# Reordered DLRM tower pipeline: one-hot products moved to the gram PSUM banks, semaphores merged, and the MLP layers' waits made finer

A Trainium2 kernel in raw Bass, reviewed for correctness before it was run.

## The reference

~~~python
import numpy as np
import jax
import jax.numpy as jnp
def _softmax(x, axis=-1):
    return jax.nn.softmax(x, axis=axis)
def _gelu(x):
    return jax.nn.gelu(x, approximate=True)
def _silu(x):
    return jax.nn.silu(x)
def _sigmoid(x):
    return jax.nn.sigmoid(x)
def _layernorm(x, axis=-1, eps=1e-05):
    m = jnp.mean(x, axis=axis, keepdims=True)
    v = jnp.var(x, axis=axis, keepdims=True)
    return (x - m) / jnp.sqrt(v + eps)
def _scatter_add(tgt, idx, src, axis=0):
    return tgt.at[idx].add(src)
def _segment_sum(src, seg, n):
    return jax.ops.segment_sum(src, seg, n)
kernel_name = 'mk_dlrm_tower_d1_rec_r8_a03df4'
def setup_inputs(seed: int=0):
    np.random.seed(seed)
    _w = jnp.asarray
    def _rec_inputs():
        import jax
        import jax.numpy as jnp
        _tk = jax.random.key(seed)
        ids = jnp.stack([jax.random.randint(jax.random.fold_in(_tk, 200 + f), (512,), 0, v, jnp.int32) for f, v in enumerate([125000, 1000, 12500, 12500, 1250, 12500, 1250, 1000, 1000, 1000, 1000, 1000, 12500, 1000, 1000, 1000, 1250, 12500, 1000, 1250, 1250, 1250, 12500, 12500, 12500, 1000])], axis=1)
        tbl_0 = 0.05 * jax.random.normal(jax.random.fold_in(_tk, 500 + 0), (125000, 128), jnp.float32)
        tbl_1 = 0.05 * jax.random.normal(jax.random.fold_in(_tk, 500 + 1), (1000, 128), jnp.float32)
        tbl_2 = 0.05 * jax.random.normal(jax.random.fold_in(_tk, 500 + 2), (12500, 128), jnp.float32)
        tbl_3 = 0.05 * jax.random.normal(jax.random.fold_in(_tk, 500 + 3), (12500, 128), jnp.float32)
        tbl_4 = 0.05 * jax.random.normal(jax.random.fold_in(_tk, 500 + 4), (1250, 128), jnp.float32)
        tbl_5 = 0.05 * jax.random.normal(jax.random.fold_in(_tk, 500 + 5), (12500, 128), jnp.float32)
        tbl_6 = 0.05 * jax.random.normal(jax.random.fold_in(_tk, 500 + 6), (1250, 128), jnp.float32)
        tbl_7 = 0.05 * jax.random.normal(jax.random.fold_in(_tk, 500 + 7), (1000, 128), jnp.float32)
        tbl_8 = 0.05 * jax.random.normal(jax.random.fold_in(_tk, 500 + 8), (1000, 128), jnp.float32)
        tbl_9 = 0.05 * jax.random.normal(jax.random.fold_in(_tk, 500 + 9), (1000, 128), jnp.float32)
        tbl_10 = 0.05 * jax.random.normal(jax.random.fold_in(_tk, 500 + 10), (1000, 128), jnp.float32)
        tbl_11 = 0.05 * jax.random.normal(jax.random.fold_in(_tk, 500 + 11), (1000, 128), jnp.float32)
        tbl_12 = 0.05 * jax.random.normal(jax.random.fold_in(_tk, 500 + 12), (12500, 128), jnp.float32)
        tbl_13 = 0.05 * jax.random.normal(jax.random.fold_in(_tk, 500 + 13), (1000, 128), jnp.float32)
        tbl_14 = 0.05 * jax.random.normal(jax.random.fold_in(_tk, 500 + 14), (1000, 128), jnp.float32)
        tbl_15 = 0.05 * jax.random.normal(jax.random.fold_in(_tk, 500 + 15), (1000, 128), jnp.float32)
        tbl_16 = 0.05 * jax.random.normal(jax.random.fold_in(_tk, 500 + 16), (1250, 128), jnp.float32)
        tbl_17 = 0.05 * jax.random.normal(jax.random.fold_in(_tk, 500 + 17), (12500, 128), jnp.float32)
        tbl_18 = 0.05 * jax.random.normal(jax.random.fold_in(_tk, 500 + 18), (1000, 128), jnp.float32)
        tbl_19 = 0.05 * jax.random.normal(jax.random.fold_in(_tk, 500 + 19), (1250, 128), jnp.float32)
        tbl_20 = 0.05 * jax.random.normal(jax.random.fold_in(_tk, 500 + 20), (1250, 128), jnp.float32)
        tbl_21 = 0.05 * jax.random.normal(jax.random.fold_in(_tk, 500 + 21), (1250, 128), jnp.float32)
        tbl_22 = 0.05 * jax.random.normal(jax.random.fold_in(_tk, 500 + 22), (12500, 128), jnp.float32)
        tbl_23 = 0.05 * jax.random.normal(jax.random.fold_in(_tk, 500 + 23), (12500, 128), jnp.float32)
        tbl_24 = 0.05 * jax.random.normal(jax.random.fold_in(_tk, 500 + 24), (12500, 128), jnp.float32)
        tbl_25 = 0.05 * jax.random.normal(jax.random.fold_in(_tk, 500 + 25), (1000, 128), jnp.float32)
        _rk = jax.random.fold_in(_tk, 7)
        r_dense_features = -0.000520686 + 1.00062 * jax.random.normal(jax.random.fold_in(_rk, 101), (512, 128), jnp.float32)
        W_top1 = 0.0405887 * jax.random.normal(jax.random.fold_in(_tk, 801), (607, 512), jnp.float32)
        W_top2 = 0.0441942 * jax.random.normal(jax.random.fold_in(_tk, 802), (512, 256), jnp.float32)
        W_top3 = 0.0625 * jax.random.normal(jax.random.fold_in(_tk, 803), (256, 1), jnp.float32)
        b_top1 = jnp.zeros((512,), jnp.float32)
        b_top2 = jnp.zeros((256,), jnp.float32)
        return (r_dense_features, ids, tbl_0, tbl_1, tbl_2, tbl_3, tbl_4, tbl_5, tbl_6, tbl_7, tbl_8, tbl_9, tbl_10, tbl_11, tbl_12, tbl_13, tbl_14, tbl_15, tbl_16, tbl_17, tbl_18, tbl_19, tbl_20, tbl_21, tbl_22, tbl_23, tbl_24, tbl_25, W_top1, b_top1, W_top2, b_top2, W_top3)
    r_dense_features, ids, tbl_0, tbl_1, tbl_2, tbl_3, tbl_4, tbl_5, tbl_6, tbl_7, tbl_8, tbl_9, tbl_10, tbl_11, tbl_12, tbl_13, tbl_14, tbl_15, tbl_16, tbl_17, tbl_18, tbl_19, tbl_20, tbl_21, tbl_22, tbl_23, tbl_24, tbl_25, W_top1, b_top1, W_top2, b_top2, W_top3 = _rec_inputs()
    def _L0_rec_setup():
        import jax, jax.numpy as jnp
        import numpy as np
        F = 26
        N = F + 1
        _TRIU_I, _TRIU_J = np.triu_indices(N, k=1)
        key = jax.random.key(seed)
        k1, k2 = jax.random.split(key)
        B, D = (2048, 128)
        dense_features = jax.random.normal(k1, (B, D), dtype=jnp.float32)
        sparse_features = jax.random.normal(k2, (B, F, D), dtype=jnp.float32)
        return {'dense_features': dense_features, 'sparse_features': sparse_features}
    _L0_rec_all = _L0_rec_setup()
    _L0_rec_in = {k: v for k, v in _L0_rec_all.items() if k in ()}
    del _L0_rec_all
    return {'r_dense_features': r_dense_features, 'ids': ids, 'tbl_0': tbl_0, 'tbl_1': tbl_1, 'tbl_2': tbl_2, 'tbl_3': tbl_3, 'tbl_4': tbl_4, 'tbl_5': tbl_5, 'tbl_6': tbl_6, 'tbl_7': tbl_7, 'tbl_8': tbl_8, 'tbl_9': tbl_9, 'tbl_10': tbl_10, 'tbl_11': tbl_11, 'tbl_12': tbl_12, 'tbl_13': tbl_13, 'tbl_14': tbl_14, 'tbl_15': tbl_15, 'tbl_16': tbl_16, 'tbl_17': tbl_17, 'tbl_18': tbl_18, 'tbl_19': tbl_19, 'tbl_20': tbl_20, 'tbl_21': tbl_21, 'tbl_22': tbl_22, 'tbl_23': tbl_23, 'tbl_24': tbl_24, 'tbl_25': tbl_25, 'W_top1': W_top1, 'b_top1': b_top1, 'W_top2': W_top2, 'b_top2': b_top2, 'W_top3': W_top3}
def reference(r_dense_features, ids, tbl_0, tbl_1, tbl_2, tbl_3, tbl_4, tbl_5, tbl_6, tbl_7, tbl_8, tbl_9, tbl_10, tbl_11, tbl_12, tbl_13, tbl_14, tbl_15, tbl_16, tbl_17, tbl_18, tbl_19, tbl_20, tbl_21, tbl_22, tbl_23, tbl_24, tbl_25, W_top1, b_top1, W_top2, b_top2, W_top3):
    import jax
    import jax.numpy as jnp
    def _L0_rec_ref(dense_features, sparse_features):
        import jax, jax.numpy as jnp
        import numpy as np
        F = 26
        N = F + 1
        _TRIU_I, _TRIU_J = np.triu_indices(N, k=1)
        combined = jnp.concatenate([dense_features[:, None, :], sparse_features], axis=1)
        interactions = jnp.einsum('bnd,bmd->bnm', combined, combined)
        interactions_flat = interactions[:, _TRIU_I, _TRIU_J]
        return jnp.concatenate([dense_features, interactions_flat], axis=1)
    e = jnp.stack([tbl_0[ids[:, 0]], tbl_1[ids[:, 1]], tbl_2[ids[:, 2]], tbl_3[ids[:, 3]], tbl_4[ids[:, 4]], tbl_5[ids[:, 5]], tbl_6[ids[:, 6]], tbl_7[ids[:, 7]], tbl_8[ids[:, 8]], tbl_9[ids[:, 9]], tbl_10[ids[:, 10]], tbl_11[ids[:, 11]], tbl_12[ids[:, 12]], tbl_13[ids[:, 13]], tbl_14[ids[:, 14]], tbl_15[ids[:, 15]], tbl_16[ids[:, 16]], tbl_17[ids[:, 17]], tbl_18[ids[:, 18]], tbl_19[ids[:, 19]], tbl_20[ids[:, 20]], tbl_21[ids[:, 21]], tbl_22[ids[:, 22]], tbl_23[ids[:, 23]], tbl_24[ids[:, 24]], tbl_25[ids[:, 25]]], axis=1)
    z = _L0_rec_ref(r_dense_features, e)
    z = z.reshape(z.shape[0], -1)
    h = jnp.concatenate([z, r_dense_features], axis=1)
    h = jnp.maximum(h @ W_top1 + b_top1, 0.0)
    h = jnp.maximum(h @ W_top2 + b_top2, 0.0)
    y = h @ W_top3
    return y
_drawn_inputs = setup_inputs
def setup_inputs(seed=0):
    import zlib
    import numpy as np
    out = dict(_drawn_inputs(seed))
    spreads = {'b_top1': (0.0, 0.1), 'b_top2': (0.0, 0.1)}
    factors = {}
    for name, (base, spread) in spreads.items():
        noise = np.random.default_rng([zlib.crc32(name.encode()), seed]).standard_normal(out[name].shape)
        drawn = base * np.exp(spread * noise) if base else spread * noise
        out[name] = jnp.asarray(drawn.astype(out[name].dtype))
    for name, factor in factors.items():
        out[name] = (out[name] * factor).astype(out[name].dtype)
    return out
~~~

## The kernel before

This version passed the check below.

~~~python
from contextlib import ExitStack
import concourse.bass as bass
from concourse import mybir
ALU = mybir.AluOpType
ACT = mybir.ActivationFunctionType
F32 = mybir.dt.float32
F32R = mybir.dt.float32r
I32 = mybir.dt.int32
P = 128
QUAD = 32
TABLES = 26
FEATURES = TABLES + 1
H1, H2 = 512, 256
M1, M2 = H1 // P, H2 // P
ONEHOT = [1, 7, 8, 9, 10, 11, 13, 14]
GATHERED = [f for f in range(TABLES) if f not in ONEHOT]
SLOTS = [0] + [f + 1 for f in GATHERED] + [f + 1 for f in ONEHOT] + [0]
DENSE_AGAIN = FEATURES
FIRST_ONEHOT = 1 + len(GATHERED)
PER_GROUP = 4
GROUPS = -(-len(GATHERED) // PER_GROUP)
RING = 8
TBL_P = 125
TBL_RING = 3
VEC_RING = 8
ACT_EVERY = 4
ACT_RING = 4
COUPLES = TABLES // 2
CHUNKS = -(-COUPLES // 4)
BLOCK = 4
PART = 8
PARTS = P // (PART * BLOCK)
def pair_row(a, b):
    i, j = min(a, b), max(a, b)
    return P + i * FEATURES - i * (i + 1) // 2 + j - i - 1
def takes_second(slot, u):
    if slot == 0 or slot == DENSE_AGAIN:
        return slot == DENSE_AGAIN
    v, second = divmod(slot - 1, 2)
    return bool(second) if v > u else not second
def pe_order(tiles):
    order = [("dense", 0, 0)]
    groups = [("group", t, g) for t in range(tiles) for g in range(GROUPS)]
    def take(n):
        for _ in range(min(n, len(groups))):
            order.append(groups.pop(0))
    for h in range(len(ONEHOT)):
        take(1)
        order.append(("onehot", h, 0))
    for t in range(tiles):
        while groups and groups[0][1] <= t:
            take(1)
        for k in range(PARTS):
            order.append(("gram", t, k))
            if t:
                order.append(("l1", t - 1, k))
            if k:
                take(1)
        if t:
            order += [("l2", t - 1, m) for m in range(M2)]
            take(1)
            order.append(("l3", t - 1, 0))
    order += [("l1", tiles - 1, m) for m in range(M1)]
    order += [("l2", tiles - 1, m) for m in range(M2)]
    order.append(("l3", tiles - 1, 0))
    return order
def dlrm_tower_kernel(nc, dense, ids, ids_rows, tables, w_pairs, w_dense, w_top2, columns, second, out):
    B = dense.shape[0]
    TILES = B // P
    NH = len(ONEHOT)
    DEPTH = tables[ONEHOT[0]].shape[0] // TBL_P
    order = pe_order(TILES)
    units = [s for s in order if s[0] in ("dense", "group", "onehot")]
    unit_of = {s: n for n, s in enumerate(units)}
    last_unit = [max([unit_of["group", t, g] for g in range(GROUPS)] +
                     [unit_of["onehot", h, 0] for h in range(NH)]) for t in range(TILES)]
    def by_act(k):
        return k % ACT_EVERY == ACT_EVERY - 1
    act_tiles = [k for k in range(DEPTH) if by_act(k)]
    vec_tiles = [k for k in range(DEPTH) if not by_act(k)]
    def group_tables(g):
        return range(g * PER_GROUP, min((g + 1) * PER_GROUP, len(GATHERED)))
    ctx = ExitStack()
    with ctx:
        def sb(name, shape, dt=F32):
            return ctx.enter_context(nc.sbuf_tensor(name, shape, dt))
        def pb(name, shape, dt=F32):
            return ctx.enter_context(nc.psum_tensor(name, shape, dt))
        def sem(name):
            return ctx.enter_context(nc.semaphore(name))
        feat = sb("feat", [P, B, QUAD])
        dense_rows = sb("dense_rows", [P, TILES, P])
        dense_t = sb("dense_t", [P, B])
        rows = sb("rows", [P, RING, PER_GROUP, P])
        ids_sb = sb("ids_sb", [P, TILES, TABLES], I32)
        ident = sb("ident", [P, P])
        ids_all = sb("ids_all", [P, NH, B], I32)
        row_no_i = sb("row_no_i", [P, DEPTH], I32)
        row_no = sb("row_no", [P, DEPTH])
        minus_row_no = sb("minus_row_no", [P, DEPTH])
        tbl = sb("tbl", [P, TBL_RING, DEPTH, P])
        tbl_hi = sb("tbl_hi", [P, TBL_RING, DEPTH, P], F32R)
        tbl_lo = sb("tbl_lo", [P, TBL_RING, DEPTH, P], F32R)
        vec_onehot = sb("vec_onehot", [P, VEC_RING, B], F32R)
        act_onehot = sb("act_onehot", [P, ACT_RING, B], F32R)
        distance = sb("distance", [P, B])
        w1 = sb("w1", [P, CHUNKS, H1])
        wd2 = sb("wd2", [P, 2, H1])
        wd = wd2[:, 0, :]
        y = wd2[0:1, 1, :]
        w2 = sb("w2", [P, M1, H2])
        columns_sb = sb("columns_sb", [P, M2 + M1 + M2])
        w3, b1, b2 = columns_sb[:, 0:M2], columns_sb[:, M2:M2 + M1], columns_sb[:, M2 + M1:]
        second_sb = sb("second_sb", [P, CHUNKS, PART], I32)
        pairs = sb("pairs", [P, 2, CHUNKS, P])
        h1 = sb("h1", [P, M1, P])
        h2 = sb("h2", [P, M2, P])
        unit_ps = [pb(f"unit_ps{i}", [P, B]) for i in range(2)]
        gram_ps = [pb(f"gram_ps{i}", [P, PART, P]) for i in range(2)]
        mlp_ps = [pb(f"mlp_ps{i}", [P, 4, P]) for i in range(2)]
        rows_landed = [sem(f"rows_landed{r}") for r in range(RING)]
        ids_landed = sem("ids_landed")
        ids_all_landed = [sem(f"ids_all_landed{w}") for w in range(NH // 2)]
        dense_landed = sem("dense_landed")
        tbl_landed = [sem(f"tbl_landed{r}") for r in range(TBL_RING)]
        w1_landed = sem("w1_landed")
        wd_landed = sem("wd_landed")
        w2_landed = sem("w2_landed")
        columns_landed = sem("columns_landed")
        second_landed = sem("second_landed")
        ident_zeroed = sem("ident_zeroed")
        ident_ready = sem("ident_ready")
        iota_ready = sem("iota_ready")
        row_no_ready = sem("row_no_ready")
        pads_zeroed = sem("pads_zeroed")
        pairs_zeroed = sem("pairs_zeroed")
        wd_ready = sem("wd_ready")
        group_read = sem("group_read")
        unit_ready = sem("unit_ready")
        unit_stored = sem("unit_stored")
        tbl_hi_ready = sem("tbl_hi_ready")
        tbl_lo_ready = sem("tbl_lo_ready")
        tbl_used = sem("tbl_used")
        vec_onehot_ready = sem("vec_onehot_ready")
        vec_onehot_used = sem("vec_onehot_used")
        distance_ready = sem("distance_ready")
        act_onehot_ready = sem("act_onehot_ready")
        act_onehot_used = sem("act_onehot_used")
        gram_ready = sem("gram_ready")
        first_stored = sem("first_stored")
        second_stored = sem("second_stored")
        l1_ready = sem("l1_ready")
        h1_stored = sem("h1_stored")
        l2_ready = sem("l2_ready")
        h2_stored = sem("h2_stored")
        l3_ready = sem("l3_ready")
        y_stored = sem("y_stored")
        out_written = sem("out_written")
        block = ctx.enter_context(nc.Block())
        def couple_parts(s, which, part, t):
            lo = s * QUAD + part * PART
            for q in range(4):
                n = len(range(q, COUPLES, 4))
                c0 = s * TABLES + 2 * q + which
                src = gram_ps[part % 2][QUAD * s:QUAD * s + FEATURES + 1, :, c0:c0 + 8 * (n - 1) + 1:8]
                dst = pairs[QUAD * q:QUAD * q + FEATURES + 1, t % 2, 0:n, lo:lo + PART]
                yield dst, src.rearrange("p x c -> p c x"), second_sb[QUAD * q:QUAD * q + FEATURES + 1, 0:n, :]
        @block.sync
        def _(sp):
            def load_table(h):
                if h >= TBL_RING:
                    sp.wait_ge(tbl_lo_ready, h - TBL_RING + 1)
                src = tables[ONEHOT[h]].rearrange("(p k) d -> p k d", k=DEPTH)
                even = TBL_P // 16 * 16
                sp.dma_start(tbl[0:even, h % TBL_RING, :, :], src[0:even]).then_inc(tbl_landed[h % TBL_RING], 16)
                sp.dma_start(tbl[even:TBL_P, h % TBL_RING, :, :], src[even:TBL_P]).then_inc(tbl_landed[h % TBL_RING], 16)
            def load_ids(w):
                sp.dma_start(ids_all[:, 2 * w:2 * w + 2, :],
                             ids_rows[2 * w:2 * w + 2, :].rearrange("(a h) b -> a h b", a=1).broadcast_to((P, 2, B)))\
                    .then_inc(ids_all_landed[w], 16)
            sp.dma_start(ids_sb[:, :, :], ids.rearrange("p (t f) -> p t f", t=TILES)).then_inc(ids_landed, 16)
            load_table(0)
            load_ids(0)
            load_table(1)
            sp.dma_start(dense_rows[:, :, :], dense.rearrange("(t p) d -> p t d", p=P)).then_inc(dense_landed, 16)
            for h in range(2, NH):
                if h % 2 == 0:
                    load_ids(h // 2)
                load_table(h)
            sp.dma_start(second_sb[:, :, :], second.rearrange("p (c x) -> p c x", c=CHUNKS)).then_inc(second_landed, 16)
            sp.dma_start(wd2[:, :, :], w_dense.rearrange("(a p) n -> p a n", p=P)).then_inc(wd_landed, 16)
            sp.dma_start(w1[:, :, :], w_pairs.rearrange("p (c n) -> p c n", n=H1)).then_inc(w1_landed, 16)
            sp.dma_start(w2[:, :, :], w_top2.rearrange("(k p) n -> p k n", p=P)).then_inc(w2_landed, 16)
            sp.dma_start(columns_sb[:, :], columns).then_inc(columns_landed, 16)
            sp.wait_ge(y_stored, TILES)
            sp.dma_start(out.rearrange("(a b) n -> a (b n)", a=1), y[:, :]).then_inc(out_written, 16)
            sp.wait_ge(out_written, 16)
        @block.gpsimd
        def _(pool):
            nc.gpsimd.memset(ident[:, :], 0.0).then_inc(ident_zeroed, 1)
            nc.gpsimd.iota(row_no_i[:, :], [[1, DEPTH]], base=0, channel_multiplier=DEPTH).then_inc(iota_ready, 1)
            pool.wait_ge(ident_zeroed, 1)
            nc.gpsimd.affine_select(out=ident[:, :], in_=ident[:, :], compare_op=ALU.not_equal, fill=1.0,
                                    base=0, pattern=[[-1, P]], channel_multiplier=1).then_inc(ident_ready, 1)
            pool.wait_ge(ids_landed, 16)
            for n in range(TILES * GROUPS):
                t, g = divmod(n, GROUPS)
                if n >= RING:
                    pool.wait_ge(group_read, n - RING + 1)
                for k, i in enumerate(group_tables(g)):
                    f = GATHERED[i]
                    nc.gpsimd.indirect_dma_start(
                        out=rows[:, n % RING, k, :], out_offset=None, in_=tables[f],
                        in_offset=bass.IndirectOffsetOnAxis(ap=ids_sb[:, t, f:f + 1], axis=0),
                    ).then_inc(rows_landed[n % RING], 16)
        @block.scalar
        def _(act):
            def table_hi(h):
                act.wait_ge(tbl_landed[h % TBL_RING], 32 * (h // TBL_RING + 1))
                if h >= TBL_RING:
                    act.wait_ge(tbl_used, h - TBL_RING + 1)
                nc.scalar.activation(tbl_hi[0:TBL_P, h % TBL_RING, :, :], tbl[0:TBL_P, h % TBL_RING, :, :], ACT.Copy)\
                    .then_inc(tbl_hi_ready, 1)
            def onehot_tiles(h):
                if h == 0:
                    act.wait_ge(row_no_ready, 2)
                act.wait_ge(ids_all_landed[h // 2], 16)
                for j, k in enumerate(act_tiles):
                    i = h * len(act_tiles) + j
                    if i:
                        act.wait_ge(act_onehot_ready, i)
                    nc.scalar.activation(distance[0:TBL_P, :], ids_all[0:TBL_P, h, :], ACT.Square,
                                         bias=minus_row_no[0:TBL_P, k:k + 1]).then_inc(distance_ready, 1)
                    if i >= ACT_RING:
                        act.wait_ge(act_onehot_used, i - ACT_RING + 1)
                    act.wait_ge(distance_ready, i + 1)
                    nc.scalar.activation(act_onehot[0:TBL_P, i % ACT_RING, :], distance[0:TBL_P, :], ACT.Relu,
                                         bias=1.0, scale=-1.0).then_inc(act_onehot_ready, 1)
            table_hi(0)
            onehot_tiles(0)
            for step in order:
                kind, a, b = step
                if kind == "onehot" and a + 1 < NH:
                    table_hi(a + 1)
                    onehot_tiles(a + 1)
                if kind in ("dense", "group", "onehot"):
                    ps = unit_ps[unit_of[step] % 2]
                    act.wait_ge(unit_ready, unit_of[step] + 1)
                    if kind == "dense":
                        nc.scalar.activation(dense_t[:, :].rearrange("p (t s x) -> p t s x", t=TILES, s=BLOCK),
                                             ps[:, :].rearrange("p (t x s) -> p t s x", t=TILES, s=BLOCK), ACT.Copy)
                        nc.scalar.activation(feat[:, :, 0], ps[:, :], ACT.Copy)
                        last = nc.scalar.activation(feat[:, :, DENSE_AGAIN], ps[:, :], ACT.Copy)
                    elif kind == "group":
                        n, s = len(group_tables(b)), 1 + group_tables(b)[0]
                        last = nc.scalar.activation(feat[:, a * P:(a + 1) * P, s:s + n],
                                                    ps[:, 0:n * P].rearrange("p (k x) -> p x k", x=P), ACT.Copy)
                    else:
                        last = nc.scalar.activation(feat[:, :, FIRST_ONEHOT + a], ps[:, :], ACT.Copy)
                    last.then_inc(unit_stored, 1)
                elif kind == "gram":
                    act.wait_ge(gram_ready, PARTS * a + b + 1)
                    if a == 0 and b == 0:
                        act.wait_ge(pairs_zeroed, 1)
                    if a >= 2 and b == 0:
                        act.wait_ge(l1_ready, M1 * (a - 1))
                    for s in range(4):
                        for dst, src, _ in couple_parts(s, 0, b, a):
                            last = nc.scalar.activation(dst, src, ACT.Copy)
                        last.then_inc(first_stored, 1)
                elif kind == "l1":
                    act.wait_ge(l1_ready, M1 * a + b + 1)
                    if a == 0 and b == 0:
                        act.wait_ge(columns_landed, 16)
                    if a and b == 0:
                        act.wait_ge(l2_ready, M2 * a)
                    nc.scalar.activation(h1[:, b, :], mlp_ps[b % 2][:, 0, :], ACT.Relu, bias=b1[:, b:b + 1])\
                        .then_inc(h1_stored, 1)
                elif kind == "l2":
                    act.wait_ge(l2_ready, M2 * a + b + 1)
                    if a and b == 0:
                        act.wait_ge(l3_ready, a)
                    nc.scalar.activation(h2[:, b, :], mlp_ps[b % 2][:, 1, :], ACT.Relu, bias=b2[:, b:b + 1])\
                        .then_inc(h2_stored, 1)
                elif kind == "l3":
                    act.wait_ge(l3_ready, a + 1)
                    if a == 0:
                        act.wait_ge(wd_ready, 1)
                    nc.scalar.activation(y[:, a * P:(a + 1) * P].rearrange("p (x s) -> p s x", s=BLOCK),
                                         mlp_ps[0][0:1, 2, :].rearrange("p (s x) -> p s x", s=BLOCK), ACT.Copy)\
                        .then_inc(y_stored, 1)
        @block.vector
        def _(dve):
            dve.wait_ge(iota_ready, 1)
            nc.vector.tensor_copy(row_no[:, :], row_no_i[:, :]).then_inc(row_no_ready, 1)
            nc.vector.tensor_scalar(minus_row_no[:, :], row_no_i[:, :], -1.0, None, ALU.mult).then_inc(row_no_ready, 1)
            nc.vector.memset(pairs[:, :, :, :], 0.0).then_inc(pairs_zeroed, 1)
            dve.wait_ge(row_no_ready, 2)
            for h in range(NH):
                dve.wait_ge(tbl_hi_ready, h + 1)
                if h >= TBL_RING:
                    dve.wait_ge(tbl_used, h - TBL_RING + 1)
                nc.vector.tensor_tensor(tbl_lo[0:TBL_P, h % TBL_RING, :, :], tbl[0:TBL_P, h % TBL_RING, :, :],
                                        tbl_hi[0:TBL_P, h % TBL_RING, :, :].bitcast(F32), ALU.subtract)\
                    .then_inc(tbl_lo_ready, 1)
                dve.wait_ge(ids_all_landed[h // 2], 16)
                for j, k in enumerate(vec_tiles):
                    i = h * len(vec_tiles) + j
                    if i >= VEC_RING:
                        dve.wait_ge(vec_onehot_used, i - VEC_RING + 1)
                    nc.vector.tensor_scalar(vec_onehot[0:TBL_P, i % VEC_RING, :], ids_all[0:TBL_P, h, :],
                                            row_no[0:TBL_P, k:k + 1], None, ALU.is_equal).then_inc(vec_onehot_ready, 1)
                if h == 0:
                    nc.vector.memset(feat[:, :, FEATURES + 1:QUAD], 0.0).then_inc(pads_zeroed, 1)
            dve.wait_ge(wd_landed, 16)
            nc.vector.tensor_tensor(wd[:, :], wd2[:, 0, :], wd2[:, 1, :], ALU.add).then_inc(wd_ready, 1)
            dve.wait_ge(second_landed, 16)
            for t in range(TILES):
                for part in range(PARTS):
                    for s in range(4):
                        dve.wait_ge(first_stored, 4 * (PARTS * t + part) + s + 1)
                        for dst, src, mask in couple_parts(s, 1, part, t):
                            last = nc.vector.copy_predicated(dst, mask, src)
                    last.then_inc(second_stored, 1)
        @block.tensor
        def _(pe):
            pe.wait_ge(ident_ready, 1)
            def bank(step):
                u = unit_of[step]
                if u >= 2:
                    pe.wait_ge(unit_stored, u - 1)
                return unit_ps[u % 2]
            def dense_unit():
                pe.wait_ge(dense_landed, 16)
                ps = bank(("dense", 0, 0))
                for t in range(TILES):
                    last = nc.tensor.transpose(ps[:, t * P:(t + 1) * P], dense_rows[:, t, :], ident[:, :])
                last.then_inc(unit_ready, 1)
            def group(t, g):
                n = t * GROUPS + g
                ps = bank(("group", t, g))
                pe.wait_ge(rows_landed[n % RING],
                           sum(16 * len(group_tables(m % GROUPS)) for m in range(n % RING, n + 1, RING)))
                for k in range(len(group_tables(g))):
                    last = nc.tensor.transpose(ps[:, k * P:(k + 1) * P], rows[:, n % RING, k, :], ident[:, :])
                last.then_inc(unit_ready, 1)
                pe.wait_ge(unit_ready, unit_of["group", t, g] + 1)
                pe.sem_inc(group_read, 1)
            def onehot_product(h):
                ps = bank(("onehot", h, 0))
                pe.wait_ge(tbl_lo_ready, h + 1)
                for k in range(DEPTH):
                    if by_act(k):
                        i = h * len(act_tiles) + act_tiles.index(k)
                        pe.wait_ge(act_onehot_ready, i + 1)
                        tile, used = act_onehot[0:TBL_P, i % ACT_RING, :], act_onehot_used
                    else:
                        i = h * len(vec_tiles) + vec_tiles.index(k)
                        pe.wait_ge(vec_onehot_ready, i + 1)
                        tile, used = vec_onehot[0:TBL_P, i % VEC_RING, :], vec_onehot_used
                    nc.tensor.matmul(ps[:, :], tbl_hi[0:TBL_P, h % TBL_RING, k, :], tile, start=(k == 0), stop=False)
                    nc.tensor.matmul(ps[:, :], tbl_lo[0:TBL_P, h % TBL_RING, k, :], tile,
                                     start=False, stop=(k == DEPTH - 1)).then_inc(used, 1)
                pe.wait_ge(used, i + 1)
                pe.sem_inc(tbl_used, 1)
                pe.sem_inc(unit_ready, 1)
            def gram(t, part):
                n = PARTS * t + part
                if part == 0:
                    if t == 0:
                        pe.wait_ge(pads_zeroed, 1)
                    pe.wait_ge(unit_stored, last_unit[t] + 1)
                if n >= 2:
                    pe.wait_ge(second_stored, n - 1)
                for x in range(PART):
                    b = t * P + (part * PART + x) * BLOCK
                    last = nc.tensor.matmul(gram_ps[part % 2][:, x, 0:BLOCK * TABLES],
                                            feat[:, b:b + BLOCK, :].rearrange("p s f -> p (s f)"),
                                            feat[:, b:b + BLOCK, 1:FEATURES], start=True, stop=True)
                last.then_inc(gram_ready, 1)
            def layer1(t, m):
                if t == 0 and m == 0:
                    pe.wait_ge(w1_landed, 16)
                    pe.wait_ge(wd_ready, 1)
                if m == 0:
                    pe.wait_ge(second_stored, PARTS * (t + 1))
                    if t:
                        pe.wait_ge(y_stored, t)
                if m >= 2:
                    pe.wait_ge(h1_stored, M1 * t + m - 1)
                ps = mlp_ps[m % 2][:, 0, :]
                nc.tensor.matmul(ps, wd[:, m * P:(m + 1) * P], dense_t[:, t * P:(t + 1) * P], start=True, stop=False)
                for c in range(CHUNKS):
                    k = QUAD * min(4, COUPLES - 4 * c)
                    last = nc.tensor.matmul(ps, w1[0:k, c, m * P:(m + 1) * P], pairs[0:k, t % 2, c, :],
                                            start=False, stop=(c == CHUNKS - 1))
                last.then_inc(l1_ready, 1)
            def layer2(t, m):
                if t == 0 and m == 0:
                    pe.wait_ge(w2_landed, 16)
                pe.wait_ge(h1_stored, M1 * (t + 1))
                for k in range(M1):
                    last = nc.tensor.matmul(mlp_ps[m % 2][:, 1, :], w2[:, k, m * P:(m + 1) * P], h1[:, k, :],
                                            start=(k == 0), stop=(k == M1 - 1))
                last.then_inc(l2_ready, 1)
            def layer3(t):
                pe.wait_ge(h2_stored, M2 * (t + 1))
                for k in range(M2):
                    last = nc.tensor.matmul(mlp_ps[0][0:1, 2, :], w3[:, k:k + 1], h2[:, k, :],
                                            start=(k == 0), stop=(k == M2 - 1))
                last.then_inc(l3_ready, 1)
            for kind, a, b in order:
                if kind == "dense":
                    dense_unit()
                elif kind == "group":
                    group(a, b)
                elif kind == "onehot":
                    onehot_product(a)
                elif kind == "gram":
                    gram(a, b)
                elif kind == "l1":
                    layer1(a, b)
                elif kind == "l2":
                    layer2(a, b)
                elif kind == "l3":
                    layer3(a)
def kernel(**inputs):
    import numpy as np
    from concourse import bacc
    from concourse.bass_utils import run_bass_kernel_spmd
    nc = bacc.Bacc("TRN2", target_bir_lowering=False, num_devices=1)
    arrays = {}
    def arg(name, a):
        a = np.ascontiguousarray(a)
        arrays[name] = a
        return nc.dram_tensor(name, a.shape, mybir.dt.from_np(a.dtype), kind="ExternalInput").ap()
    given = {k: np.asarray(v) for k, v in inputs.items()}
    B = given["ids"].shape[0]
    w_top1 = given["W_top1"]
    w_pairs = np.zeros((P, CHUNKS, H1), w_top1.dtype)
    second = np.zeros((P, CHUNKS, PART), np.int32)
    for u in range(COUPLES):
        c, q = divmod(u, 4)
        for slot in range(FEATURES + 1):
            other = 1 + 2 * u + int(takes_second(slot, u))
            second[QUAD * q + slot, c] = takes_second(slot, u)
            if slot != 2 + 2 * u:
                w_pairs[QUAD * q + slot, c] = w_top1[pair_row(SLOTS[slot], SLOTS[other])]
    dense = arg("dense", given["r_dense_features"])
    ids = arg("ids", given["ids"].reshape(B // P, P, TABLES).transpose(1, 0, 2).reshape(P, -1))
    ids_rows = arg("ids_rows", given["ids"].T[ONEHOT])
    tables = [arg(f"tbl_{f}_dram", given[f"tbl_{f}"]) for f in range(TABLES)]
    args = [
        arg("w_pairs", w_pairs.reshape(P, -1)),
        arg("w_dense", np.concatenate([w_top1[:P], w_top1[-P:]])),
        arg("w_top2", given["W_top2"]),
        arg("columns", np.concatenate([given[k].reshape(-1, P).T for k in ("W_top3", "b_top1", "b_top2")], axis=1)),
        arg("second", second.reshape(P, -1)),
    ]
    out = nc.dram_tensor("out", (B, 1), F32, kind="ExternalOutput").ap()
    dlrm_tower_kernel(nc, dense, ids, ids_rows, tables, *args, out)
    r = run_bass_kernel_spmd(nc, [arrays], core_ids=[0])
    return r.results[0]["out"]
~~~

## The change

The revision shortens stalls on the tensor engine by starting with the one-hot products, double-buffering them in the idle gram banks, and spreading the MLP steps through the gram steps. Completion signals ride on the last matmul or transpose instead of separate tensor-engine waits and increments, and the third layer moves into the rotating unit banks. One-hot tiles are dealt to ScalarE one in five across all tables, with a two-slot distance buffer. Layers 1 to 3 wait for their operands piece by piece, so early matmuls can start before the last operand is stored.

~~~diff
--- before.py
+++ after.py
@@ -22,9 +22,9 @@
 RING = 8
 TBL_P = 125
 TBL_RING = 3
 VEC_RING = 8
-ACT_EVERY = 4
+ACT_EVERY = 5
 ACT_RING = 4
 COUPLES = TABLES // 2
 CHUNKS = -(-COUPLES // 4)
 BLOCK = 4
@@ -38,30 +38,37 @@
         return slot == DENSE_AGAIN
     v, second = divmod(slot - 1, 2)
     return bool(second) if v > u else not second
 def pe_order(tiles):
-    order = [("dense", 0, 0)]
+    order = []
     groups = [("group", t, g) for t in range(tiles) for g in range(GROUPS)]
     def take(n):
         for _ in range(min(n, len(groups))):
             order.append(groups.pop(0))
     for h in range(len(ONEHOT)):
+        order.append(("onehot", h, 0))
+        if h == 0:
+            order.append(("dense", 0, 0))
         take(1)
-        order.append(("onehot", h, 0))
     for t in range(tiles):
         while groups and groups[0][1] <= t:
             take(1)
         for k in range(PARTS):
             order.append(("gram", t, k))
-            if t:
+            if k == PARTS - 1 and t:
+                order += [("l2", t - 1, m) for m in range(M2)]
+            elif t:
                 order.append(("l1", t - 1, k))
-            if k:
+                if k == PARTS - 2:
+                    order.append(("l1", t - 1, k + 1))
+            if k or not t:
                 take(1)
-        if t:
-            order += [("l2", t - 1, m) for m in range(M2)]
-            take(1)
+        if t and t < tiles - 1:
             order.append(("l3", t - 1, 0))
-    order += [("l1", tiles - 1, m) for m in range(M1)]
+    for m in range(M1):
+        order.append(("l1", tiles - 1, m))
+        if m == 0:
+            order.append(("l3", tiles - 2, 0))
     order += [("l2", tiles - 1, m) for m in range(M2)]
     order.append(("l3", tiles - 1, 0))
     return order
 def dlrm_tower_kernel(nc, dense, ids, ids_rows, tables, w_pairs, w_dense, w_top2, columns, second, out):
@@ -69,16 +76,12 @@
     TILES = B // P
     NH = len(ONEHOT)
     DEPTH = tables[ONEHOT[0]].shape[0] // TBL_P
     order = pe_order(TILES)
-    units = [s for s in order if s[0] in ("dense", "group", "onehot")]
+    units = [s for s in order if s[0] in ("dense", "group", "l3")]
     unit_of = {s: n for n, s in enumerate(units)}
-    last_unit = [max([unit_of["group", t, g] for g in range(GROUPS)] +
-                     [unit_of["onehot", h, 0] for h in range(NH)]) for t in range(TILES)]
-    def by_act(k):
-        return k % ACT_EVERY == ACT_EVERY - 1
-    act_tiles = [k for k in range(DEPTH) if by_act(k)]
-    vec_tiles = [k for k in range(DEPTH) if not by_act(k)]
+    act_tiles = [n for n in range(NH * DEPTH) if n % ACT_EVERY == ACT_EVERY - 1]
+    vec_tiles = [n for n in range(NH * DEPTH) if n % ACT_EVERY != ACT_EVERY - 1]
     def group_tables(g):
         return range(g * PER_GROUP, min((g + 1) * PER_GROUP, len(GATHERED)))
     ctx = ExitStack()
     with ctx:
@@ -102,9 +105,9 @@
         tbl_hi = sb("tbl_hi", [P, TBL_RING, DEPTH, P], F32R)
         tbl_lo = sb("tbl_lo", [P, TBL_RING, DEPTH, P], F32R)
         vec_onehot = sb("vec_onehot", [P, VEC_RING, B], F32R)
         act_onehot = sb("act_onehot", [P, ACT_RING, B], F32R)
-        distance = sb("distance", [P, B])
+        distance = sb("distance", [P, 2, B])
         w1 = sb("w1", [P, CHUNKS, H1])
         wd2 = sb("wd2", [P, 2, H1])
         wd = wd2[:, 0, :]
         y = wd2[0:1, 1, :]
@@ -119,9 +122,9 @@
         gram_ps = [pb(f"gram_ps{i}", [P, PART, P]) for i in range(2)]
         mlp_ps = [pb(f"mlp_ps{i}", [P, 4, P]) for i in range(2)]
         rows_landed = [sem(f"rows_landed{r}") for r in range(RING)]
         ids_landed = sem("ids_landed")
-        ids_all_landed = [sem(f"ids_all_landed{w}") for w in range(NH // 2)]
+        ids_all_landed = [sem(f"ids_all_landed{h}") for h in range(NH)]
         dense_landed = sem("dense_landed")
         tbl_landed = [sem(f"tbl_landed{r}") for r in range(TBL_RING)]
         w1_landed = sem("w1_landed")
         wd_landed = sem("wd_landed")
@@ -134,14 +137,14 @@
         row_no_ready = sem("row_no_ready")
         pads_zeroed = sem("pads_zeroed")
         pairs_zeroed = sem("pairs_zeroed")
         wd_ready = sem("wd_ready")
-        group_read = sem("group_read")
         unit_ready = sem("unit_ready")
         unit_stored = sem("unit_stored")
+        product_ready = sem("product_ready")
+        product_stored = sem("product_stored")
         tbl_hi_ready = sem("tbl_hi_ready")
         tbl_lo_ready = sem("tbl_lo_ready")
-        tbl_used = sem("tbl_used")
         vec_onehot_ready = sem("vec_onehot_ready")
         vec_onehot_used = sem("vec_onehot_used")
         distance_ready = sem("distance_ready")
         act_onehot_ready = sem("act_onehot_ready")
@@ -152,12 +155,16 @@
         l1_ready = sem("l1_ready")
         h1_stored = sem("h1_stored")
         l2_ready = sem("l2_ready")
         h2_stored = sem("h2_stored")
-        l3_ready = sem("l3_ready")
-        y_stored = sem("y_stored")
         out_written = sem("out_written")
         block = ctx.enter_context(nc.Block())
+        def released(tiles, i, used):
+            if tiles[i] % DEPTH == DEPTH - 1:
+                return product_ready, tiles[i] // DEPTH + 1
+            return used, sum(n % DEPTH != DEPTH - 1 for n in tiles[:i + 1])
+        def product_bank(h):
+            return gram_ps[h % 2][:, 0:B // P, :].rearrange("p a x -> p (a x)")
         def couple_parts(s, which, part, t):
             lo = s * QUAD + part * PART
             for q in range(4):
                 n = len(range(q, COUPLES, 4))
@@ -173,27 +180,26 @@
                 src = tables[ONEHOT[h]].rearrange("(p k) d -> p k d", k=DEPTH)
                 even = TBL_P // 16 * 16
                 sp.dma_start(tbl[0:even, h % TBL_RING, :, :], src[0:even]).then_inc(tbl_landed[h % TBL_RING], 16)
                 sp.dma_start(tbl[even:TBL_P, h % TBL_RING, :, :], src[even:TBL_P]).then_inc(tbl_landed[h % TBL_RING], 16)
-            def load_ids(w):
-                sp.dma_start(ids_all[:, 2 * w:2 * w + 2, :],
-                             ids_rows[2 * w:2 * w + 2, :].rearrange("(a h) b -> a h b", a=1).broadcast_to((P, 2, B)))\
-                    .then_inc(ids_all_landed[w], 16)
+            def load_ids(h):
+                sp.dma_start(ids_all[:, h, :], ids_rows[h:h + 1, :].broadcast_to((P, B)))\
+                    .then_inc(ids_all_landed[h], 16)
             sp.dma_start(ids_sb[:, :, :], ids.rearrange("p (t f) -> p t f", t=TILES)).then_inc(ids_landed, 16)
             load_table(0)
             load_ids(0)
             load_table(1)
+            load_ids(1)
             sp.dma_start(dense_rows[:, :, :], dense.rearrange("(t p) d -> p t d", p=P)).then_inc(dense_landed, 16)
             for h in range(2, NH):
-                if h % 2 == 0:
-                    load_ids(h // 2)
                 load_table(h)
+                load_ids(h)
             sp.dma_start(second_sb[:, :, :], second.rearrange("p (c x) -> p c x", c=CHUNKS)).then_inc(second_landed, 16)
             sp.dma_start(wd2[:, :, :], w_dense.rearrange("(a p) n -> p a n", p=P)).then_inc(wd_landed, 16)
             sp.dma_start(w1[:, :, :], w_pairs.rearrange("p (c n) -> p c n", n=H1)).then_inc(w1_landed, 16)
             sp.dma_start(w2[:, :, :], w_top2.rearrange("(k p) n -> p k n", p=P)).then_inc(w2_landed, 16)
             sp.dma_start(columns_sb[:, :], columns).then_inc(columns_landed, 16)
-            sp.wait_ge(y_stored, TILES)
+            sp.wait_ge(unit_stored, len(units))
             sp.dma_start(out.rearrange("(a b) n -> a (b n)", a=1), y[:, :]).then_inc(out_written, 16)
             sp.wait_ge(out_written, 16)
         @block.gpsimd
         def _(pool):
@@ -205,9 +211,9 @@
             pool.wait_ge(ids_landed, 16)
             for n in range(TILES * GROUPS):
                 t, g = divmod(n, GROUPS)
                 if n >= RING:
-                    pool.wait_ge(group_read, n - RING + 1)
+                    pool.wait_ge(unit_ready, unit_of[("group",) + divmod(n - RING, GROUPS)] + 1)
                 for k, i in enumerate(group_tables(g)):
                     f = GATHERED[i]
                     nc.gpsimd.indirect_dma_start(
                         out=rows[:, n % RING, k, :], out_offset=None, in_=tables[f],
@@ -217,47 +223,52 @@
         def _(act):
             def table_hi(h):
                 act.wait_ge(tbl_landed[h % TBL_RING], 32 * (h // TBL_RING + 1))
                 if h >= TBL_RING:
-                    act.wait_ge(tbl_used, h - TBL_RING + 1)
+                    act.wait_ge(product_ready, h - TBL_RING + 1)
                 nc.scalar.activation(tbl_hi[0:TBL_P, h % TBL_RING, :, :], tbl[0:TBL_P, h % TBL_RING, :, :], ACT.Copy)\
                     .then_inc(tbl_hi_ready, 1)
             def onehot_tiles(h):
                 if h == 0:
                     act.wait_ge(row_no_ready, 2)
-                act.wait_ge(ids_all_landed[h // 2], 16)
-                for j, k in enumerate(act_tiles):
-                    i = h * len(act_tiles) + j
-                    if i:
-                        act.wait_ge(act_onehot_ready, i)
-                    nc.scalar.activation(distance[0:TBL_P, :], ids_all[0:TBL_P, h, :], ACT.Square,
+                act.wait_ge(ids_all_landed[h], 16)
+                mine = [(i, n % DEPTH) for i, n in enumerate(act_tiles) if n // DEPTH == h]
+                for i, k in mine:
+                    if i >= 2:
+                        act.wait_ge(act_onehot_ready, i - 1)
+                    nc.scalar.activation(distance[0:TBL_P, i % 2, :], ids_all[0:TBL_P, h, :], ACT.Square,
                                          bias=minus_row_no[0:TBL_P, k:k + 1]).then_inc(distance_ready, 1)
+                for i, k in mine:
                     if i >= ACT_RING:
-                        act.wait_ge(act_onehot_used, i - ACT_RING + 1)
+                        act.wait_ge(*released(act_tiles, i - ACT_RING, act_onehot_used))
                     act.wait_ge(distance_ready, i + 1)
-                    nc.scalar.activation(act_onehot[0:TBL_P, i % ACT_RING, :], distance[0:TBL_P, :], ACT.Relu,
+                    nc.scalar.activation(act_onehot[0:TBL_P, i % ACT_RING, :], distance[0:TBL_P, i % 2, :], ACT.Relu,
                                          bias=1.0, scale=-1.0).then_inc(act_onehot_ready, 1)
             table_hi(0)
             onehot_tiles(0)
+            table_hi(1)
             for step in order:
                 kind, a, b = step
-                if kind == "onehot" and a + 1 < NH:
-                    table_hi(a + 1)
-                    onehot_tiles(a + 1)
-                if kind in ("dense", "group", "onehot"):
+                if kind == "onehot":
+                    if a + 2 < NH:
+                        table_hi(a + 2)
+                    if a + 1 < NH:
+                        onehot_tiles(a + 1)
+                    act.wait_ge(product_ready, a + 1)
+                    nc.scalar.activation(feat[:, :, FIRST_ONEHOT + a], product_bank(a), ACT.Copy)\
+                        .then_inc(product_stored, 1)
+                elif kind in ("dense", "group"):
                     ps = unit_ps[unit_of[step] % 2]
                     act.wait_ge(unit_ready, unit_of[step] + 1)
                     if kind == "dense":
                         nc.scalar.activation(dense_t[:, :].rearrange("p (t s x) -> p t s x", t=TILES, s=BLOCK),
                                              ps[:, :].rearrange("p (t x s) -> p t s x", t=TILES, s=BLOCK), ACT.Copy)
                         nc.scalar.activation(feat[:, :, 0], ps[:, :], ACT.Copy)
                         last = nc.scalar.activation(feat[:, :, DENSE_AGAIN], ps[:, :], ACT.Copy)
-                    elif kind == "group":
+                    else:
                         n, s = len(group_tables(b)), 1 + group_tables(b)[0]
                         last = nc.scalar.activation(feat[:, a * P:(a + 1) * P, s:s + n],
                                                     ps[:, 0:n * P].rearrange("p (k x) -> p x k", x=P), ACT.Copy)
-                    else:
-                        last = nc.scalar.activation(feat[:, :, FIRST_ONEHOT + a], ps[:, :], ACT.Copy)
                     last.then_inc(unit_stored, 1)
                 elif kind == "gram":
                     act.wait_ge(gram_ready, PARTS * a + b + 1)
                     if a == 0 and b == 0:
@@ -278,18 +289,18 @@
                         .then_inc(h1_stored, 1)
                 elif kind == "l2":
                     act.wait_ge(l2_ready, M2 * a + b + 1)
                     if a and b == 0:
-                        act.wait_ge(l3_ready, a)
+                        act.wait_ge(unit_ready, unit_of["l3", a - 1, 0] + 1)
                     nc.scalar.activation(h2[:, b, :], mlp_ps[b % 2][:, 1, :], ACT.Relu, bias=b2[:, b:b + 1])\
                         .then_inc(h2_stored, 1)
                 elif kind == "l3":
-                    act.wait_ge(l3_ready, a + 1)
+                    act.wait_ge(unit_ready, unit_of[step] + 1)
                     if a == 0:
                         act.wait_ge(wd_ready, 1)
                     nc.scalar.activation(y[:, a * P:(a + 1) * P].rearrange("p (x s) -> p s x", s=BLOCK),
-                                         mlp_ps[0][0:1, 2, :].rearrange("p (s x) -> p s x", s=BLOCK), ACT.Copy)\
-                        .then_inc(y_stored, 1)
+                                         unit_ps[unit_of[step] % 2][0:1, 0:P].rearrange("p (s x) -> p s x", s=BLOCK),
+                                         ACT.Copy).then_inc(unit_stored, 1)
         @block.vector
         def _(dve):
             dve.wait_ge(iota_ready, 1)
             nc.vector.tensor_copy(row_no[:, :], row_no_i[:, :]).then_inc(row_no_ready, 1)
@@ -298,17 +309,19 @@
             dve.wait_ge(row_no_ready, 2)
             for h in range(NH):
                 dve.wait_ge(tbl_hi_ready, h + 1)
                 if h >= TBL_RING:
-                    dve.wait_ge(tbl_used, h - TBL_RING + 1)
+                    dve.wait_ge(product_ready, h - TBL_RING + 1)
                 nc.vector.tensor_tensor(tbl_lo[0:TBL_P, h % TBL_RING, :, :], tbl[0:TBL_P, h % TBL_RING, :, :],
                                         tbl_hi[0:TBL_P, h % TBL_RING, :, :].bitcast(F32), ALU.subtract)\
                     .then_inc(tbl_lo_ready, 1)
-                dve.wait_ge(ids_all_landed[h // 2], 16)
-                for j, k in enumerate(vec_tiles):
-                    i = h * len(vec_tiles) + j
+                dve.wait_ge(ids_all_landed[h], 16)
+                for i, n in enumerate(vec_tiles):
+                    if n // DEPTH != h:
+                        continue
+                    k = n % DEPTH
                     if i >= VEC_RING:
-                        dve.wait_ge(vec_onehot_used, i - VEC_RING + 1)
+                        dve.wait_ge(*released(vec_tiles, i - VEC_RING, vec_onehot_used))
                     nc.vector.tensor_scalar(vec_onehot[0:TBL_P, i % VEC_RING, :], ids_all[0:TBL_P, h, :],
                                             row_no[0:TBL_P, k:k + 1], None, ALU.is_equal).then_inc(vec_onehot_ready, 1)
                 if h == 0:
                     nc.vector.memset(feat[:, :, FEATURES + 1:QUAD], 0.0).then_inc(pads_zeroed, 1)
@@ -343,34 +356,34 @@
                            sum(16 * len(group_tables(m % GROUPS)) for m in range(n % RING, n + 1, RING)))
                 for k in range(len(group_tables(g))):
                     last = nc.tensor.transpose(ps[:, k * P:(k + 1) * P], rows[:, n % RING, k, :], ident[:, :])
                 last.then_inc(unit_ready, 1)
-                pe.wait_ge(unit_ready, unit_of["group", t, g] + 1)
-                pe.sem_inc(group_read, 1)
             def onehot_product(h):
-                ps = bank(("onehot", h, 0))
+                if h >= 2:
+                    pe.wait_ge(product_stored, h - 1)
                 pe.wait_ge(tbl_lo_ready, h + 1)
                 for k in range(DEPTH):
-                    if by_act(k):
-                        i = h * len(act_tiles) + act_tiles.index(k)
+                    n = h * DEPTH + k
+                    if n in act_tiles:
+                        i = act_tiles.index(n)
                         pe.wait_ge(act_onehot_ready, i + 1)
                         tile, used = act_onehot[0:TBL_P, i % ACT_RING, :], act_onehot_used
                     else:
-                        i = h * len(vec_tiles) + vec_tiles.index(k)
+                        i = vec_tiles.index(n)
                         pe.wait_ge(vec_onehot_ready, i + 1)
                         tile, used = vec_onehot[0:TBL_P, i % VEC_RING, :], vec_onehot_used
-                    nc.tensor.matmul(ps[:, :], tbl_hi[0:TBL_P, h % TBL_RING, k, :], tile, start=(k == 0), stop=False)
-                    nc.tensor.matmul(ps[:, :], tbl_lo[0:TBL_P, h % TBL_RING, k, :], tile,
-                                     start=False, stop=(k == DEPTH - 1)).then_inc(used, 1)
-                pe.wait_ge(used, i + 1)
-                pe.sem_inc(tbl_used, 1)
-                pe.sem_inc(unit_ready, 1)
+                    nc.tensor.matmul(product_bank(h), tbl_hi[0:TBL_P, h % TBL_RING, k, :], tile,
+                                     start=(k == 0), stop=False)
+                    nc.tensor.matmul(product_bank(h), tbl_lo[0:TBL_P, h % TBL_RING, k, :], tile,
+                                     start=False, stop=(k == DEPTH - 1))\
+                        .then_inc(product_ready if k == DEPTH - 1 else used, 1)
             def gram(t, part):
                 n = PARTS * t + part
                 if part == 0:
                     if t == 0:
                         pe.wait_ge(pads_zeroed, 1)
-                    pe.wait_ge(unit_stored, last_unit[t] + 1)
+                        pe.wait_ge(product_stored, NH)
+                    pe.wait_ge(unit_stored, unit_of["group", t, GROUPS - 1] + 1)
                 if n >= 2:
                     pe.wait_ge(second_stored, n - 1)
                 for x in range(PART):
                     b = t * P + (part * PART + x) * BLOCK
@@ -381,35 +394,37 @@
             def layer1(t, m):
                 if t == 0 and m == 0:
                     pe.wait_ge(w1_landed, 16)
                     pe.wait_ge(wd_ready, 1)
-                if m == 0:
-                    pe.wait_ge(second_stored, PARTS * (t + 1))
-                    if t:
-                        pe.wait_ge(y_stored, t)
+                if t and m < 2:
+                    pe.wait_ge(h2_stored, M2 * (t - 1) + m + 1)
                 if m >= 2:
                     pe.wait_ge(h1_stored, M1 * t + m - 1)
                 ps = mlp_ps[m % 2][:, 0, :]
                 nc.tensor.matmul(ps, wd[:, m * P:(m + 1) * P], dense_t[:, t * P:(t + 1) * P], start=True, stop=False)
+                if m == 0:
+                    pe.wait_ge(second_stored, PARTS * (t + 1))
                 for c in range(CHUNKS):
                     k = QUAD * min(4, COUPLES - 4 * c)
                     last = nc.tensor.matmul(ps, w1[0:k, c, m * P:(m + 1) * P], pairs[0:k, t % 2, c, :],
                                             start=False, stop=(c == CHUNKS - 1))
                 last.then_inc(l1_ready, 1)
             def layer2(t, m):
                 if t == 0 and m == 0:
                     pe.wait_ge(w2_landed, 16)
-                pe.wait_ge(h1_stored, M1 * (t + 1))
                 for k in range(M1):
+                    if m == 0:
+                        pe.wait_ge(h1_stored, M1 * t + k + 1)
                     last = nc.tensor.matmul(mlp_ps[m % 2][:, 1, :], w2[:, k, m * P:(m + 1) * P], h1[:, k, :],
                                             start=(k == 0), stop=(k == M1 - 1))
                 last.then_inc(l2_ready, 1)
             def layer3(t):
-                pe.wait_ge(h2_stored, M2 * (t + 1))
+                ps = bank(("l3", t, 0))
                 for k in range(M2):
-                    last = nc.tensor.matmul(mlp_ps[0][0:1, 2, :], w3[:, k:k + 1], h2[:, k, :],
+                    pe.wait_ge(h2_stored, M2 * t + k + 1)
+                    last = nc.tensor.matmul(ps[0:1, 0:P], w3[:, k:k + 1], h2[:, k, :],
                                             start=(k == 0), stop=(k == M2 - 1))
-                last.then_inc(l3_ready, 1)
+                last.then_inc(unit_ready, 1)
             for kind, a, b in order:
                 if kind == "dense":
                     dense_unit()
                 elif kind == "group":
~~~

## The check

The check is the build for the chip, then a run in the instruction-level simulator with its race detector on. The run must end, and the outputs must be finite and agree with the reference within bounds. The ways it can end:

A. it passes
B. a data race: two accesses to the same memory (SBUF, PSUM or DRAM) that nothing orders, a PSUM bank conflict among them
C. a semaphore race: a wait that different increments can meet, or an increment or clear that is not ordered with a wait and can change what the wait sees
D. deadlock or hang: instructions wait on each other for ever, whether the build finds the cycle, the simulator stops, or the run times out
E. NaN or inf turns up in an output or on the way
F. wrong values: finite, but they differ from the reference by more than the check allows
G. a read of memory that was never written or still holds another tile's data, or an access out of bounds
H. the build refuses the kernel: no space, an operand or instruction that the hardware rules do not allow, or a check of the builder such as low-precision accumulation
I. the chip stops the program with an error

## The review, before the run

With B=512: TILES=4, NH=8, DEPTH=8, GROUPS=5, PARTS=4, M1=4, M2=2. `pe_order` gives 25 units (1 dense, 20 groups, 4 l3).

**Units.** `bank` waits for `unit_stored` u-1, so unit u-2 has left the bank. PE and ACT follow the same order. The last l3 is unit 24, so SP's wait for 25 covers every write of `y`. Safe.

**Gather ring.** Pool waits for `unit_ready` of group n-8, signalled by that group's last transpose. Safe.

**One-hot rings.** `act_tiles` is 4, 9, …, 59 (12 tiles) and `vec_tiles` has 52. Only ACT tile 39 ends a product on the ACT side. `released` sends such tiles to `product_ready` and leaves them out of the `used` count, matching `.then_inc(product_ready if k == DEPTH - 1 else used, 1)`. ACT tile 11 waits for tile 7 through `product_ready` 5, which ACT has already passed. No cycle.

**distance.** At most two ACT tiles fall in one table, so both Squares can precede both Relus. `act_onehot_ready` i-1 frees slot i%2. Safe.

**Tables.** `table_hi(a+2)` needs `product_ready` a, passed one step earlier. That product also implies `tbl_lo` was computed, so DVE's read of `tbl_hi` is finished. Safe.

**Product banks.** The first half of `gram_ps[h % 2]` is one 2 KiB bank. Product h waits for `product_stored` h-1, and gram(0,0) waits for all eight. Safe.

**Gram, pairs, feat.** `second_stored` n-1 frees the gram banks. ACT and DVE read the same quadrants, but DVE waits for `first_stored` before it reads each one. `l1_ready` guards `pairs`. `unit_stored` and `product_stored` cover `feat`. Safe.

**h1, h2, y.** ACT waits for `l2_ready` before rewriting `h1`, and for the previous l3's `unit_ready` before rewriting `h2`. `wd_ready` guards `y` inside `wd2`. Safe.

**Build.** SBUF is about 188 KiB per partition, PSUM exactly 8 banks, semaphores about 52. The `[1, B]` broadcast is ordinary.

**mlp_ps, least trusted.** `mlp_ps[0]` is one bank. It holds l1(t,0) and l1(t,2) in `[:, 0, :]` and l2(t,0) in `[:, 1, :]`. Layer 1 respects the whole bank: m<2 waits for `h2_stored`, m>=2 for `h1_stored`.

Layer 2 used to wait for `h1_stored` M1*(t+1), so all layer-1 reads were over. It now does `pe.wait_ge(h1_stored, M1 * t + k + 1)` inside the k loop. The k=0 matmul needs only h1 block 0, and k=1 only block 1. Both write `mlp_ps[0][:, 1, :]`. ACT's read of l1(t,2) from `mlp_ps[0][:, 0, :]` is signalled by the value M1*t+3, which PE awaits only at k=2.

Other orderings for t=0: l1(0,3) waits for `h1_stored` 2. group(2,3) waits for unit 12. gram(1,3) waits for `second_stored` 6, which proves ACT's gram(1,1) but not its later l1(0,2). ACT still has gram(1,2), sixteen copies, ahead of that read, so PE can easily reach l2(0,0) first. For t=3, l2(3,0) directly follows l1(3,3), whose wait proves only l1(3,1). No edge exists on any trip.

The bytes are disjoint, and `start=True` clears bits, not data, so values would survive in a plain simulation. The Trainium skill's PSUM page says a TensorE write and a ScalarE access to the same bank and quadrant collide even at disjoint columns. All four quadrants are shared here. A detector that works by bank should report it. l2(t,1) in bank 1 is safe, since k=3 of l2(t,0) already awaited every block.

The remaining doubt is whether the detector orders PSUM by bank or only by bytes or by simulated overlap.

Chances: A 0.23, B 0.69, C 0.02, D 0.02, E 0.005, F 0.01, G 0.005, H 0.015, I 0.005.

Forecast: B

## The result

The version failed with a data race.

~~~text
PsumBankConflict: PSUM bank conflict (core 0): PE WRITE(mlp_ps0) and the earlier Activation READ(mlp_ps0) both use PSUM bank 6, partitions 0-31, and nothing orders them: the earlier instruction is Activation instruction #171 and engine PE is only synchronized with Activation instructions through #153. Two engines may not access one 2048-byte PSUM bank within the same 32-partition quadrant at the same time, reads included and whether or not their bytes overlap (here partitions 0-127 on Activation and 0-127 on PE): the bank is one single-ported RAM per partition and the hardware does not arbitrate. On trn2 the NEFF runs to completion and NRT reports TRAINIUM_NC_ERROR_TYPE_PSUM_COLLISION (NRT_EXEC_COMPLETED_WITH_ERR, code 1004), a colliding read can return corrupted data and a colliding Activation or DVE write is mostly dropped; measured for every pairing of a PE write, an Activation read or write and a DVE read or write in one block, clean across quadrants and across banks. Order the two with a semaphore wait, or put them on different banks. (neuron-cc's scheduler fences such pairs, in a pass concourse does not run; Tile serializes the accesses to each PSUM bank.)
Prior Instruction I-586 : ACT Activation wait:S[l1_ready]>=3 out=[dt.float32@h1_set+256:[[512, 128], [1, 128]]] in=[dt.float32@mlp_ps0_set:[[512, 128], [1, 128]], dt.float32@columns_sb_set+4:[[8, 128], [1, 1]], 1, 0] func=ActivationFunctionType.Relu  update:S[h1_stored]++1
Current Instruction I-1663 :  PE Matmult wait:S[h1_stored]>=1 out=[dt.float32@mlp_ps0_set+128:[[512, 128], [1, 128]]] in=[dt.float32@h1_set:[[512, 128], [1, 128]], dt.float32@w2_set:[[1024, 128], [1, 128]]] start_tensor_calc=True stop_tensor_calc=False tile_size=(128, 128) tile_position=(0, 0) 
~~~

## The repair

A later version passed the same check. Against the failing version:

~~~diff
--- before.py
+++ after.py
@@ -413,7 +413,7 @@
                     pe.wait_ge(w2_landed, 16)
                 for k in range(M1):
                     if m == 0:
-                        pe.wait_ge(h1_stored, M1 * t + k + 1)
+                        pe.wait_ge(h1_stored, M1 * t + max(k + 1, M1 - 1))
                     last = nc.tensor.matmul(mlp_ps[m % 2][:, 1, :], w2[:, k, m * P:(m + 1) * P], h1[:, k, :],
                                             start=(k == 0), stop=(k == M1 - 1))
                 last.then_inc(l2_ready, 1)
~~~

## Why

The fault is the layer-2 wait, which went from `pe.wait_ge(h1_stored, M1 * (t + 1))` before the loop to this, inside the k loop:

`pe.wait_ge(h1_stored, M1 * t + k + 1)`

The old wait did two jobs. It said that the `h1` blocks were ready, and it said that ScalarE had finished all four layer-1 reads of `mlp_ps`. The new wait does the first job block by block, and the second not before k = 3.

The output `mlp_ps[m % 2][:, 1, :]` shares its bank with `mlp_ps[m % 2][:, 0, :]`. For m = 0 that is the bank holding l1(t, 0) and l1(t, 2). The k = 0 matmul needs only `h1` block 0, but it writes the bank from which ScalarE may still be reading l1(t, 2).

Both instructions in the message can be identified.
- The earlier one waits for `l1_ready` >= 3, writes `h1` at element 256 (block 2) and takes the bias at column 4, which is M2 + 2. It is l1(0, 2).
- The later one waits for `h1_stored` >= 1, writes `mlp_ps0` at element 128 (slot 1) and starts its group. It is the k = 0 matmul of l2(0, 0).
- Bank 6 fits the allocation: two unit banks, then four gram banks, then `mlp_ps0`.

The synchronisation numbers agree too. For t = 1, `pe_order` gives gram(1,1), l1(0,1), group(2,2), gram(1,2), l1(0,2), l1(0,3), group(2,3), gram(1,3), l2(0,0).

If l1(0,2) is Activation instruction #171, the sixteen copies of gram(1,2) are #155 to #170. The store of group(2,2) is then #154, and l1(0,1) is #153. PE's newest knowledge of ScalarE comes from l1(0,3), which waits for `h1_stored` M1 * t + m - 1 = 2, the increment of l1(0,1). That is the "through #153" of the message.

The waits in between prove less. group(2,3) needs unit 12 stored. gram(1,3) needs `second_stored` 6, which reaches back only to gram(1,1). The k = 0 wait for 1 adds nothing, so no edge covers l1(0,2).

The repair is the single line `pe.wait_ge(h1_stored, M1 * t + max(k + 1, M1 - 1))`. Its offsets for k = 0 to 3 are 3, 3, 3, 4, where they were 1, 2, 3, 4. Only ScalarE's layer-1 steps increment `h1_stored`, in order, so M1 * t + 3 means that l1(t, 2) has been read. That is the last layer-1 read of bank 6 in the tile.

This cures the fault; it does not merely quiet the check. PE gets a real semaphore order before its first write. The last layer-1 read, l1(t, 3), is in `mlp_ps[1]`, so it may still overlap l2(t, 0). l2(t, 1), which writes that other bank, starts after the wait for 4. The repair changes nothing else, so the ring, product-bank, table and unit-bank changes had no part in this fault.

The evidence does not settle whether the two accesses overlapped in time in the simulator, because the message reports a missing order. It shows one conflict, at t = 0. By the code, later trips lacked the edge as well; no separate run shows them. Whether the output values would have been right is also not run.

## On a chip

Yes, it can do harm whenever the two accesses overlap in time, and no wait prevented that. The Trainium skill's PSUM page (memories/02-psum.md) measures a TensorE write against a ScalarE read in one bank and quadrant, disjoint columns included: the run ends with status 1004 and the read mostly returns wrong data, which here would go into `h1` block 2. No chip run of this kernel is shown.

## The review in hindsight

The review was right in letter and in place. The deciding step was to read the new wait as a bank release as well as a data wait: "The k=0 matmul needs only h1 block 0, and k=1 only block 1", set against ScalarE's read of l1(t, 2) from another slot of the same bank.

It then searched the intervening waits for a substitute edge and found none. Its item "l1(0,3) waits for `h1_stored` 2" is the synchronisation point that the tool reports. It also saw that l2(t, 1) was safe because of the k = 3 wait, which is why raising only the early k values is enough.

Its remaining doubt was whether the detector orders PSUM by bank or only by bytes or by simulated overlap. The message answers it: "nothing orders them" and "whether or not their bytes overlap". The remark that PE can "easily reach l2(0,0) first" is a guess about timing that no run confirms; the missing order did not depend on it.

## What to carry to other kernels

When one wait for a whole stage is split into waits per block, list everything that the old wait ordered, including other engines' reads and writes of the PSUM bank about to be written. Judge PSUM hazards by bank and 32-partition quadrant: disjoint slots of one bank still conflict where they share a quadrant. For each new early write, find the last access to that bank and quadrant by each other engine and the semaphore value that proves it finished; check that a wait ahead of the write reaches at least that value.
